# A change to a kernel

A Trainium2 kernel in raw Bass. Each change is traced through the code before it is run; then its result is given, and at the end why.

## The inputs

From the reference program:

~~~python
kernel_name = 'mk_metaformer_d4_conv_nhwc256_r4_f9f41d'
~~~

The reference program's inputs, by name, type and shape:

~~~text
x: float32 [2, 16, 16, 64]
L0_conv_in_proj_w: float32 [64, 256]
L0_conv_conv_w: float32 [128, 128, 3, 3]
L0_conv_conv_b: float32 [128]
L0_conv_xproj_w: float32 [192, 128]
L0_conv_dt_w: float32 [4, 128, 16]
L0_conv_dt_b: float32 [4, 128]
L0_conv_A_logs: float32 [4, 128, 16]
L0_conv_Ds: float32 [4, 128]
L0_conv_out_proj_w: float32 [128, 64]
L0_ffn_Wr: float32 [64, 8]
L0_ffn_br: float32 [8]
L0_ffn_ln_g: float32 [8, 64]
L0_ffn_ln_b: float32 [8, 64]
L0_ffn_W1: float32 [8, 64, 256]
L0_ffn_b1: float32 [8, 256]
L0_ffn_W2: float32 [8, 256, 64]
L0_ffn_b2: float32 [8, 64]
L1_conv_qkv_w: float32 [192, 64]
L1_conv_qkv_b: float32 [192]
L1_conv_proj_w: float32 [64, 64]
L1_conv_proj_b: float32 [64]
L1_conv_rpb: float32 [8, 13, 13]
L1_ffn_Wg: float32 [64, 8]
L1_ffn_bg: float32 [8]
L1_ffn_W1: float32 [8, 64, 256]
L1_ffn_b1: float32 [8, 256]
L1_ffn_W2: float32 [8, 256, 64]
L1_ffn_b2: float32 [8, 64]
L2_conv_W1: float32 [64, 16]
L2_conv_b1: float32 [16]
L2_conv_W2: float32 [16, 36]
L2_conv_b2: float32 [36]
L2_ffn_gate_w: float32 [64, 8]
L2_ffn_gate_b: float32 [8]
L2_ffn_w1: float32 [8, 64, 256]
L2_ffn_b1: float32 [8, 256]
L2_ffn_w2: float32 [8, 256, 64]
L2_ffn_b2: float32 [8, 64]
L3_conv_W: float32 [64, 64]
L3_ffn_gate_w: float32 [64, 16]
L3_ffn_gate_b: float32 [16]
L3_ffn_w1: float32 [16, 64, 128]
L3_ffn_w2: float32 [16, 64, 128]
L3_ffn_w3: float32 [16, 128, 64]
~~~

## The kernel

This version passes the check below. Parts that the changes do not touch are left out, as marked.

~~~python
from contextlib import ExitStack
import concourse.bass as bass
from concourse import mybir
import numpy as np
ALU = mybir.AluOpType
ACT = mybir.ActivationFunctionType
F32 = mybir.dt.float32
BF16 = mybir.dt.bfloat16
X_AXIS = mybir.AxisListType.X
P = 128
BATCH, SIDE, CH = 2, 16, 64
TOKENS = BATCH * SIDE * SIDE
# ... lines 13 to 15 left out
IMAGES, HALF, TPI = BATCH, TOKENS // BATCH, TOKENS // BATCH // P
# ... lines 17 to 22 left out
SEQ = SIDE * SIDE
PAIRS_PER_DIR = GROUPS * PER_GROUP // 2
# ... lines 25 to 27 left out
HEADS, HEAD_CH, WIN = 8, 8, 7
KEY_ROWS = 11
KEYS = KEY_ROWS * SIDE
KEY_HALF = KEYS // 2
KEY_ROW0 = [0, 5]
HEAD_SCALE = float(HEAD_CH) ** -0.5
UNITS = TB * HEADS
HEAD_PAIRS = HEADS // 2
TAPS, INV_GROUPS, INV_HID = 9, 4, 16
# ... lines 37 to 41 left out
NORMS = [(n, im) for n in range(1, 6) for im in range(IMAGES)] + [(6, 0), (7, 0), (6, 1), (7, 1)]
# ... lines 43 to 52 left out
TURNS = [turn for both in COPIED_AT for turn in both]
BC_AT = [PAIRS_PER_DIR * k + ii for k in range(DIRS - 1) for ii in (3, 5)]
def image_of(i):
    return (i - WHOLE) // UNITS_PER_IMAGE if i >= WHOLE else None
# ... lines 57 to 67 stand in the diff
    ctx = ExitStack()
    with ctx:
        def sb(name, shape, dt=F32):
            return ctx.enter_context(nc.sbuf_tensor(name, shape, dt))
        def sem(name):
            return ctx.enter_context(nc.semaphore(name))
        ps = ctx.enter_context(nc.psum_tensor("ps", [P, 8, BANK], F32))
        def bank(i):
            return ps[:, i, :]
# ... lines 77 to 84 left out
        def turn_bank(n, im):
            if n == 0:
                return bank(im)
            if (n, im) == (1, 0):
                return bank(7)
            if (n, im) == (1, 1):
                return bank(6)
            if (n, im) in ((4, 1), (5, 0)):
                return bank(7)
            if (n, im) == (7, 0):
                return bank(3)
            return bank(0)
# ... lines 97 to 102 left out
        def four_bank(im, q, t=0):
# ... lines 104 to 106 left out
        def img(v, im):
            return v[:, HALF * im:HALF * im + HALF]
        def of_image(im):
            return range(TPI * im, TPI * im + TPI)
        def norm_no(n, im):
            return NORMS.index((n, im)) + 1 if n else 0
# ... lines 113 to 128 left out
        def col(name, i=0):
            o = COLS_AT[name][0] + i
            return cols[:, o:o + 1]
        def colv(name):
            o, n = COLS_AT[name]
            return cols[:, o:o + n]
# ... lines 135 to 139 left out
        xt = sb("xt", [P, TOKENS])
# ... lines 141 to 148 left out
        aexp = sb("aexp", [P, 64])
        aneg = sb("aneg", [P, 64])
        w_out = sb("w_out", [P, CH])
        idle = sb("idle", [P, 512], BF16)
# ... lines 153 to 158 stand in the diff
        w_i1 = sb("w_i1", [P, INV_HID])
        w_i2 = sb("w_i2", [P, 5, P])
        w_pt = sb("w_pt", [P, CH])
        arena = sb("arena", [P, ARENA])
# ... lines 163 to 181 left out
        hid = view(0, 16 * HALF).rearrange("p (r l) -> p r l", l=HALF)
        yb = view(4096, 8 * HALF).rearrange("p (q l) -> p q l", l=HALF)
# ... lines 184 to 190 left out
        qf = view(0, 1024).rearrange("p (a l) -> p a l", a=2)
        kf = view(1024, 1024).rearrange("p (a l) -> p a l", a=2)
        sm = view(5120, 16 * KEYS).rearrange("p (r k) -> p r k", r=16)
        pr = view(7936, 16 * KEYS).rearrange("p (r k) -> p r k", r=16)
# ... lines 195 to 210 left out
        mx = sb("mx", [P, UNITS]); nmx = sb("nmx", [P, UNITS]); rsum = sb("rsum", [P, UNITS]); rrec = sb("rrec", [P, UNITS])
        load = {n: sem("l_" + n) for n in LOADS}
        dve_step, pool_step = sem("dve_step"), sem("pool_step")
        spread_var, unscale_ready, half_ready = sem("spread_var"), sem("unscale_ready"), sem("half_ready")
        var_ready, rstd_ready, ln_ready = sem("var_ready"), sem("rstd_ready"), sem("ln_ready")
        xt_padded, w_i2_padded = sem("xt_padded"), sem("w_i2_padded")
        xt_ps, resid = [sem("xt_ps_0"), sem("xt_ps_1")], sem("resid")
        xt_sb = [sem("xt_sb_act"), sem("xt_sb_dve")]
        zeroed = sem("zeroed")
        prep_ps, fdt_ps, aexp_ready, aneg_ready = sem("prep_ps"), sem("fdt_ps"), sem("aexp_ready"), sem("aneg_ready")
        fdt_sb, bias_seen, w1_scaled = sem("fdt_sb"), sem("bias_seen"), sem("w1_scaled")
        xi_ps, z_ps, xp_ready, conv_ps, u0_ready = sem("xi_ps"), sem("z_ps"), sem("xp_ready"), sem("conv_ps"), sem("u0_ready")
        zs_ready = sem("zs_ready")
        rev_ps, u_ready, dts_ps, delta_ready = sem("rev_ps"), sem("u_ready"), sem("dts_ps"), sem("delta_ready")
        delta_u_ready = [sem(f"delta_u_{k}") for k in range(DIRS)]
        u_back_ready = sem("u_back_ready")
        b1f_ready, hc_last = sem("b1f_ready"), sem("hc_last")
        bc_ps, bc_sb, diag_ready = sem("bc_ps"), sem("bc_sb"), sem("diag_ready")
        first_cols_zero, bias_half = sem("first_cols_zero"), sem("bias_half")
        dspread, uspread, exp_done = sem("dspread"), sem("uspread"), sem("exp_done")
        mul_done, scan_done, hc_done, sum_done = sem("mul_done"), sem("scan_done"), sem("hc_done"), sem("sum_done")
        gated_ready, proj_ps = sem("gated_ready"), sem("proj_ps")
        logits, gap, gap_act, count_read = (sem(n) for n in ("logits", "gap", "gap_act", "count_read"))
        hid_ps, hid_ready, y_ready, y_turned, comb = (sem(n) for n in ("hid_ps", "hid_ready", "y_ready", "y_turned", "comb"))
        yb_act, yb_dve = sem("yb_act"), sem("yb_dve")
        acc_ready, gate_ready, last_four = sem("acc_ready"), sem("gate_ready"), sem("last_four")
        logits_read = sem("logits_read")
        oh_ready, count_ps = sem("oh_ready"), sem("count_ps")
        pool_mul, copied_ps, copied_sb = sem("pool_mul"), sem("copied_ps"), sem("copied_sb")
# ... lines 240 to 246 stand in the diff
        def high(v2d):
            return v2d.bitcast(BF16).rearrange("p (l two) -> p l two", two=2)[:, :, 1]
        def tiles(v, n=TB):
            return v.rearrange("p (t e) -> p t e", t=n)
        def spread_last(v, n):
            return v.unsqueeze(2).to_broadcast([v.shape[0], v.shape[1], n])
        def probs_copy(eng, u):
            eng.wait_ge(pt_ps, u + 1)
# ... lines 255 to 262 stand in the diff
        def segments(v):
            return v.rearrange("p s (j l) -> p (s j) l", l=SEQ)
        def states_of(i):
            h = states[i % STATE_SLOTS]
# ... lines 267 to 270 left out
        def token_row(i, v):
# ... lines 272 to 274 left out
            return img(bc[:, k, v], image_of(i)).unsqueeze(1).to_broadcast([P, 4, SEQ])
# ... lines 276 to 281 left out
        def delta_u(eng, k):
            if k == 2:
                eng.wait_ge(u_ready, 1)
            elif k:
                eng.wait_ge(u_back_ready, 1 + k // 2)
            eng.wait_ge(delta_ready, k + 1)
            eng.tensor_tensor(dd[:, k, 1], dd[:, k, 0], u[:, k], ALU.mult).then_inc(delta_u_ready[k], 1)
# ... lines 289 to 292 left out
        def _(sp):
            def get(name, dst, src):
                sp.dma_start(dst, src).then_inc(load[name], 16)
# ... lines 296 to 313 left out
            get("rpb", bias[:], d["rpb"])
# ... lines 315 to 326 left out
            for im in range(IMAGES):
                sp.wait_ge(resid, len(NORMS) + 1 + im)
# ... lines 329 to 332 left out
        def _(pool):
            def norm_scale(n, im):
                tt = slice(TPI * im, TPI * im + TPI)
                pool.wait_ge(var_ready, norm_no(n, im) + 1)
                pool.tensor_tensor(rstd[:, 0, tt], ve[:, 0, tt], mhalf[:, 0, tt], ALU.pow).then_inc(rstd_ready, 1)
# ... lines 338 to 343 left out
            pool.memset(xt[:], 0.0).then_inc(xt_padded, 1)
# ... lines 345 to 354 left out
            def times_b_on_pool(n):
# ... lines 356 to 361 left out
                pool.tensor_tensor(states_of(j), inputs, token_row(j, 0), ALU.mult).then_inc(pool_mul, 1)
            delta_u(pool, 2)
            for i in range(PAIRS - HC_ON_DVE):
# ... lines 365 to 367 left out
                elif i % PAIRS_PER_DIR == 0:
# ... lines 369 to 371 left out
                if i == PAIRS - 3:
                    norm_scale(1, 0)
# ... lines 374 to 376 left out
                pool.tensor_tensor(hc_of(i), states_of(i), token_row(i, 1), ALU.mult).then_inc(hc_done, 1)
# ... lines 378 to 383 left out
            def last_quarter():
                i = PAIRS - 1
                pool.wait_ge(sum_done, (i - HC_SLOTS) // 2 + 1)
                pool.wait_ge(scan_done, PAIRS)
                pool.tensor_tensor(hc_of(i)[:, 3], states_of(i)[:, 3], img(bc[:, DIRS - 1, 1], 1), ALU.mult).then_inc(hc_done, 1)
            last_quarter()
            norm_scale(1, 1)
# ... lines 391 to 403 stand in the diff
            sums = [0]
            def summed(ins):
                sums[0] += 1
                ins.then_inc(acc_ready, 1)
# ... lines 408 to 414 left out
            norm_scale(7, 1)
# ... lines 416 to 441 left out
        def _(act):
            act.wait_ge(xt_padded, 1)
            def turned(n):
                m = P if n % 2 else CH
                act.wait_ge(xt_ps[0], n + 1)
                act.activation(xt[0:m, 0:HALF], turn_bank(n, 0)[0:m, 0:HALF], ACT.Copy).then_inc(xt_sb[0], 1)
            act.preload_act_table(ACT.Exp)
            turned(0)
            act.wait_ge(prep_ps, 1)
            act.activation(aexp[:], bank(4)[:, 0:64], ACT.Exp).then_inc(aexp_ready, 1)
            act.wait_ge(aexp_ready, 1)
            act.activation(aneg[:], aexp[:], ACT.Copy, scale=-1.0).then_inc(aneg_ready, 1)
            act.preload_act_table(ACT.Silu)
# ... lines 455 to 460 stand in the diff
            for k in range(DIRS):
                act.wait_ge(dts_ps, k + 1)
                act.activation(dd[:, k, 0], bank(k), ACT.Softplus, bias=col("dt_b", k)).then_inc(delta_ready, 1)
            act.preload_act_table(ACT.Exp)
            def bc_copy(q):
                act.wait_ge(bc_ps, q + 1)
                act.activation(bc[:, q // 2, q % 2], bank(7), ACT.Copy).then_inc(bc_sb, 1)
            def input_copy(turn):
# ... lines 469 to 472 left out
                act.activation(copied[n % 2][:, s], bank(7), ACT.Copy).then_inc(copied_sb, 1)
            def decays(i):
# ... lines 475 to 477 left out
                if i >= WHOLE:
                    for s in range(2):
                        act.wait_ge(dspread, tiles_done(i) + 3 + s)
                        for j in range(2):
# ... lines 482 to 484 left out
                            act.activation(a, a, ACT.Exp, scale=aneg[:, q:q + 1]).then_inc(exp_done, 1)
                    return
                for s, (g, m) in enumerate(pair_tiles[i]):
# ... lines 488 to 490 left out
                    act.activation(a, a, ACT.Exp, scale=aneg[:, q:q + 1]).then_inc(exp_done, 1)
            decays(0)
            bc_copy(1)
            for i in range(1, PAIRS):
                k, ii = divmod(i, PAIRS_PER_DIR)
                decays(i)
                if i == 1:
                    act.wait_ge(rev_ps, 1)
                    act.activation(u[:, 1], bank(7), ACT.Copy).then_inc(u_back_ready, 1)
                if i == 2:
                    act.wait_ge(u_back_ready, 1)
                    act.activation(grid(u[:, 3]), columns_first(u[:, 1]), ACT.Copy).then_inc(u_back_ready, 1)
# ... lines 503 to 506 left out
                if i >= PAIRS - 4:
# ... lines 508 to 510 left out
                    act.activation(o, o, ACT.Copy, scale=col("ln_g", p)).then_inc(w1_scaled, 1)
            def attended(im):
                act.wait_ge(pv, HEAD_PAIRS * im + HEAD_PAIRS)
                act.activation(at[:, im], bank(7), ACT.Copy).then_inc(at_sb, 1)
            def experts(f, im, func):
                stage = IMAGES * f + im
                base = 16 * stage
                for j in range(16):
                    act.wait_ge(hid_ps, base + j + 1)
                    p, q = divmod(j, 4)
                    blk = 4 * p + 2 * (q % 2) + q // 2
                    b1 = b1f[:, blk:blk + 1] if f == 0 else col(f"b1_{f}", blk)
                    if stage == 2 and j == 4:
                        attended(1)
                    act.activation(hid[:, j], hid_bank(stage, j)[:, 0:HALF], func, bias=b1).then_inc(hid_ready, 1)
                    if j == (11 if stage == 0 else 5 if stage == 1 else 3):
                        second_gate(f, im)
                    if j == 7:
                        biased_output(f, im, 0)
                    if j == 11 and stage == 0:
                        biased_output(f, im, 1)
                    if j == 11 and im == 1:
                        turned(LN_OF_FFN[f] + 1)
                biased_output(f, im, 2)
                if im == 0:
                    biased_output(f, im, 3)
            def biased_output(f, im, p):
                act.wait_ge(y_ready, 4 * (IMAGES * f + im) + p + 1)
                act.activation(yb[:, p], bank(y_bank(IMAGES * f + im, p))[:, 0:HALF], ACT.Identity, bias=col(f"b2_{f}", p)).then_inc(yb_act, 1)
            def second_gate(f, im):
                act.wait_ge(gap, IMAGES * f + im + 1)
                if f != 2:
                    tt = slice(TPI * im, TPI * im + TPI)
                    act.activation(th[:, tt], m2[:, tt], ACT.Tanh, scale=-0.5).then_inc(gap_act, 1)
                else:
                    ee = slice(16 * im, 16 * im + 16)
                    act.activation(ex[:, ee], dl[:, ee], ACT.Exp).then_inc(gap_act, 1)
            turned(1)
            act.preload_act_table(ACT.Gelu)
            act.wait_ge(b1f_ready, 1)
# ... lines 551 to 556 stand in the diff
                    act.activation(img(kf[:, a], im), bank(7 if im else 4)[:, HALF * a:HALF * a + HALF], ACT.Identity,
                                   bias=col("k_b", a)).then_inc(k_sb, 1)
            keys(0)
            for v in range(IMAGES * HEAD_PAIRS):
# ... lines 561 to 563 left out
                for unit in range(4 * v, 4 * v + 4):
                    act.activation(pr[:, unit % 16], sm[:, unit % 16], ACT.Exp, bias=nmx[:, unit:unit + 1],
                                   accum_out=rsum[:, unit:unit + 1]).then_inc(prob, 1)
                if v == 1:
# ... lines 568 to 578 stand in the diff
            act.preload_act_table(ACT.Exp)
            act.wait_ge(zeroed, 4)
            def involution(im):
                act.wait_ge(xt_sb[im], 5)
                act.activation(xpp[0:CH, im, 1:SIDE + 1, 1:SIDE + 1], square_of(img(xt[0:CH], im)), ACT.Copy).then_inc(pad_ready, 1)
                act.wait_ge(ih_ps, im + 1)
                act.activation(img(ih, im)[0:INV_HID], bank(1)[0:INV_HID, 0:HALF], ACT.Identity,
                               bias=col("b_i1")[0:INV_HID]).then_inc(ih_sb, 1)
            involution(0)
            involution(1)
            turned(5)
            experts(2, 0, ACT.Relu)
            experts(2, 1, ACT.Relu)
            act.preload_act_table(ACT.Silu)
            turned(7)
            def output_copy(im, q):
                act.wait_ge(y_ready, 24 + 4 * im + q + 1)
                act.activation(yb[:, 2 * q:2 * q + 2], bank(5 + q % 2).rearrange("p (g l) -> p g l", g=2), ACT.Copy).then_inc(yb_act, 1)
# ... lines 597 to 611 left out
        def _(pe):
            def keep_warm(n, into=5):
                for _ in range(n):
                    pe.matmul(bank(into), idle[:, 0:P], idle[:], start=True, stop=True)
            def turn(n, im):
                m = P if n % 2 else CH
                for t in of_image(im):
                    pe.wait_ge(ln_ready, t + 1 if n == 0 else TPI * norm_no(n, im) + TPI + t % TPI + 1)
                    last = pe.transpose(turn_bank(n, im)[0:m, (t % TPI) * P:(t % TPI + 1) * P], xn[:, t, 0:m], ident)
                last.then_inc(xt_ps[im], 1)
            def turned(n, im):
                pe.wait_ge(xt_sb[im], n + 1)
# ... lines 624 to 627 left out
            keep_warm(11, 6)
# ... lines 629 to 639 left out
            for im in range(IMAGES):
                turned(0, im)
            pe.wait_ge(xt_padded, 1)
            pe.matmul(bank(1), w_in[:, 0:INNER], xt[:], start=True, stop=True).then_inc(xi_ps, 1)
            pe.matmul(bank(6), w_in[:, INNER:], xt[:], start=True, stop=True).then_inc(z_ps, 1)
# ... lines 645 to 677 left out
            def w1_block(f, blk):
                p, q = divmod(blk, 4)
                half, o = (q // 2, (2 * p + q % 2) * P) if f < 3 else (blk // 16, blk % 16 * P)
                return w1[f][CH * half:CH * half + CH, o:o + P]
            def bias_blocks(n):
# ... lines 683 to 686 left out
                half = n // 4
# ... lines 688 to 704 left out
            def spread_delta(i):
                if i >= WHOLE:
                    for j in range(2):
                        for s, (g, m) in enumerate(four_tiles[i][j]):
                            rows_ = slice(32 * g, 32 * g + 32)
                            src = img(dd[rows_, i // PAIRS_PER_DIR, 0], image_of(i))[:, 1:SEQ]
                            dst = decay_banks(i)[:, s, SEQ * j + 1:SEQ * j + SEQ]
                            pe.matmul(dst, spread[rows_, m], src, start=True, stop=True).then_inc(dspread, 1)
                    return
                for s, (g, m) in enumerate(pair_tiles[i]):
                    rows_ = slice(32 * g, 32 * g + 32)
                    src = dd[rows_, i // PAIRS_PER_DIR, 0].rearrange("p (b l) -> p b l", b=2)[:, :, 1:SEQ]
                    dst = decay_banks(i)[:, s].rearrange("p (b l) -> p b l", b=2)[:, :, 1:SEQ]
                    pe.matmul(dst, spread[rows_, m], src, start=True, stop=True).then_inc(dspread, 1)
# ... lines 719 to 743 left out
            def spread_to_copy(turn):
# ... lines 745 to 748 left out
                pe.wait_ge(bc_sb, 2 + sum(at < TURNS[turn] for at in BC_AT))
# ... lines 750 to 804 left out
            for i in range(PAIRS):
# ... lines 806 to 825 left out
                if k < DIRS - 1 and ii in (3, 5):
                    pe.wait_ge(copied_sb, sum(turn < i for turn in TURNS))
# ... lines 828 to 833 left out
            def logits_of(f, im):
                n = E_OF[f]
                for t in of_image(im):
                    last = pe.matmul(logits_bank(f, im)[:, (t % TPI) * n:(t % TPI + 1) * n], xt[:, t * P:(t + 1) * P], wr[f][:],
                                     start=True, stop=True)
                last.then_inc(logits, 1)
            def hidden(f, im, p):
                base = 16 * (IMAGES * f + im)
                for j in (4 * p, 4 * p + 2):
                    if j >= 4:
                        pe.wait_ge(hid_ready, base + j - 2)
                    elif base == 0 and j == 0:
                        pe.wait_ge(mul_done, products_by_dve(PAIRS - 1))
                    elif base == 0:
                        pe.wait_ge(scan_done, PAIRS - 1)
                    blk = 4 * p + (j % 4) // 2
                    pe.matmul(hid_bank(IMAGES * f + im, j)[:, 0:HALF], w1_block(f, blk), img(xt[0:CH], im), start=True, stop=True)\
                      .then_inc(hid_ps, 1)
                    pe.matmul(hid_bank(IMAGES * f + im, j + 1)[:, 0:HALF], w1_block(f, blk + 2), img(xt[CH:P], im), start=True, stop=True)\
                      .then_inc(hid_ps, 1)
            def down(f, im, p):
                stage = IMAGES * f + im
                base = 16 * stage
                if p == 2:
                    pe.wait_ge(yb_act, outputs_by_act(stage) + 1)
# ... lines 859 to 862 left out
                for q in range(4):
# ... lines 864 to 866 left out
                    last = pe.matmul(ps[o:o + CH, y_bank(stage, p), 0:HALF], w2[f][:, 4 * p + 2 * (q % 2) + q // 2], hid[:, j],
                                     start=(q < 2), stop=(q >= 2), skip_group_check=True)
                last.then_inc(y_ready, 1)
            def output_turn(f, im, p):
                stage = IMAGES * f + im
                if stage == 0:
                    pe.wait_ge(yb_act, p + 1)
                elif output_on_act(stage, p):
                    pe.wait_ge(yb_act, outputs_by_act(stage) + p // 2 + p % 2 + 1)
                else:
                    pe.wait_ge(yb_dve, outputs_by_dve(stage) + p // 2 + 1)
                if p == 0:
                    pe.wait_ge(logits_read, stage + 1)
                    if f == 2:
                        pe.wait_ge(count_read, im + 1)
                if p < 3 and 3 * stage + p:
                    pe.wait_ge(comb, 3 * stage + p)
                for t in range(TPI):
                    last = pe.transpose(bank(7 if p < 3 else 0)[:, t * P:(t + 1) * P], yb[:, p, t * P:(t + 1) * P], ident)
                last.then_inc(y_turned, 1)
# ... lines 887 to 895 left out
            def experts(f, im, ahead):
                n = LN_OF_FFN[f]
                stage = IMAGES * f + im
                got(f"wr_{f}", f"w2_{f}", f"w1_{f}")
                if im == 0 and stage != 2:
                    hidden(f, 0, 0)
                hidden(f, im, 1)
                if stage == 2:
                    attention_out(1)
                if f == 2:
                    position_count(im)
                down(f, im, 0)
                hidden(f, im, 2)
                if im == 0:
                    turn(n, 1)
                elif stage != 5:
                    turn(n + 1, 0)
                down(f, im, 1)
                if stage == 5:
                    turn(6, 0)
                output_turn(f, im, 0)
                if stage == 5:
                    project(0)
                hidden(f, im, 3)
                turned(n + im, 1 - im)
                if im == 0:
                    logits_of(f, 1)
# ... lines 923 to 930 stand in the diff
                    pe.wait_ge(resid, norm_no(7, 0))
                output_turn(f, im, 3)
            def attention_out(im):
                pe.wait_ge(at_sb, im + 1)
                if im:
                    pe.wait_ge(logits_read, 3)
                for a in range(2):
                    for t in range(TPI):
                        o = HALF * a + P * t
                        last = pe.matmul(bank(0)[:, t * CH:(t + 1) * CH], at[:, im, o:o + P], w_pr[:, a],
                                         start=(a == 0 and t == 0), stop=(a == 1 and t == TPI - 1), skip_group_check=True)
                last.then_inc(apr_ps, 1)
            def project(im):
                turned(6, im)
# ... lines 945 to 953 stand in the diff
                    last.then_inc(qk_ps, 1)
            def projected_values(im):
                if im:
                    pe.wait_ge(q_sb, 4)
                for t in of_image(im):
                    for kb in range(2):
                        k0 = im * SEQ + KEY_ROW0[t % 2] * SIDE + kb * KEY_HALF
                        o = (2 * (t % TPI) + kb) * CH
                        last = pe.matmul(bank(0 if im else 5)[0:KEY_HALF, o:o + CH], xt[:, k0:k0 + KEY_HALF], w_v[:], start=True, stop=True)
                last.then_inc(v_ps, 1)
            def pair(v):
                im, m = divmod(v, HEAD_PAIRS)
# ... lines 966 to 973 stand in the diff
                    k0 = im * SEQ + KEY_ROW0[t % 2] * SIDE
                    o = 256 * (t % TPI)
                    for i, h in enumerate(heads):
                        r, a = slice(32 * (h % 4), 32 * (h % 4) + 32), h // 4
                        last = pe.matmul(bank(1 + 2 * (v % 2) + i)[:, o:o + KEYS], qf[r, a, t * P:(t + 1) * P],
# ... lines 979 to 987 stand in the diff
                        for kb in range(2):
                            o = (2 * w + kb) * P
                            last = pe.transpose(bank(5 + u % 2)[0:KEY_HALF, o:o + P],
                                                pr[:, (TPI * u + w) % 16, kb * KEY_HALF:(kb + 1) * KEY_HALF], ident)
                    last.then_inc(pt_ps, 1)
            def values_of_four(v):
                im = v // HEAD_PAIRS
                if v == 0:
                    pe.wait_ge(k_sb, 4)
                for i in range(2):
                    pe.wait_ge(pt_sb[i], v + 2)
                for w in range(TPI):
                    for kb in range(2):
                        for n in range(2):
                            for i, h in enumerate(pair(v + n)[1]):
                                o, c = 32 * (h % 4), HALF * (h // 4) + P * w
# ... lines 1004 to 1008 left out
            turned(1, 0)
# ... lines 1010 to 1022 left out
            output_turn(0, 0, 0)
# ... lines 1024 to 1026 left out
            turned(1, 1)
            logits_of(0, 1)
            output_turn(0, 0, 1)
            pe.wait_ge(yb_act, 3)
            hidden(0, 1, 0)
# ... lines 1032 to 1048 stand in the diff
                    scores(v + 2)
                if v == 1:
                    projected_values(1)
                if v == HEAD_PAIRS + 1:
                    pe.wait_ge(v_sb, 2)
                if v and v % 2 == 0:
# ... lines 1055 to 1063 stand in the diff
            logits_of(1, 0)
            got("wr_1", "w2_1", "w1_1")
            hidden(1, 0, 0)
            values_of_four(IMAGES * HEAD_PAIRS - 2)
            def involution_hidden(im):
                got("w_i1")
                pe.matmul(bank(1)[0:INV_HID, 0:HALF], w_i1[:], img(xt, im), start=True, stop=True).then_inc(ih_ps, 1)
            experts(1, 0, lambda: hidden(1, 1, 0))
            experts(1, 1, lambda: involution_hidden(0))
            got("w_i2")
            def tap_weights(im):
                pe.wait_ge(ih_sb, im + 1)
                for r in range(5):
                    m = P if r < 4 else CH
                    pe.matmul(bank(2 + r)[0:m, 0:HALF], w_i2[:, r, 0:m], img(ih, im), start=True, stop=True).then_inc(wq_ps, 1)
# ... lines 1079 to 1089 left out
            keep_warm(2, 7)
# ... lines 1091 to 1093 left out
            turned(4, 1)
# ... lines 1095 to 1100 left out
            turned(5, 0)
# ... lines 1102 to 1104 left out
            experts(2, 0, lambda: hidden(2, 1, 0))
            experts(2, 1, lambda: turn(7, 0))
            turned(7, 0)
            got("wr_3", "w2_3", "w1_3")
            def gates(im, jj):
# ... lines 1110 to 1113 left out
                for j in (2 * jj, 2 * jj + 1):
                    o = HALF * (j % 2)
                    pe.matmul(bank(a)[:, o:o + HALF], w1_block(3, j), img(xt[0:CH], im), start=True, stop=True)
                    last = pe.matmul(bank(a + 1)[:, o:o + HALF], w1_block(3, 16 + j), img(xt[CH:P], im), start=True, stop=True)
                last.then_inc(hid_ps, 1)
            def down_four(im, q):
                base = 96 + 8 * im
                if q >= 2:
                    pe.wait_ge(yb_act, outputs_by_act(IMAGES * 3) + 4 * im + q - 1)
                for p in (2 * q, 2 * q + 1):
                    pe.wait_ge(hid_ready, base + p + 1)
                    for side in range(2):
                        o = CH * side
                        last = pe.matmul(ps[o:o + CH, 5 + q % 2, HALF * (p % 2):HALF * (p % 2) + HALF], w2[3][:, 2 * p + side],
                                         hid[:, 2 * p + side], start=True, stop=True, skip_group_check=True)
                last.then_inc(y_ready, 1)
            def four_turned(im, q):
                pe.wait_ge(yb_act, outputs_by_act(IMAGES * 3) + 4 * im + q + 1)
# ... lines 1132 to 1137 left out
                elif q == 2 and im:
# ... lines 1139 to 1143 left out
                for t in range(TPI):
                    for g in range(2):
                        last = pe.transpose(four_bank(im, q, t)[:, HALF * t + P * g:HALF * t + P * g + P],
# ... lines 1147 to 1190 left out
        def _(dve):
# ... lines 1192 to 1200 left out
            def norm(n, im):
                src = x[:, n]
# ... lines 1203 to 1210 left out
                if n == 1:
                    dve.tensor_scalar(ve[:, 0, tt], mv[:, tt, 1], 1.0 + EPS[1], EPS[1] * EPS[1], ALU.mult, ALU.add).then_inc(var_ready, 1)
# ... lines 1213 to 1229 left out
            def turned(n):
                m = P if n % 2 else CH
                dve.wait_ge(xt_ps[1], n + 1)
                dve.tensor_copy(xt[0:m, HALF:], turn_bank(n, 1)[0:m, 0:HALF]).then_inc(xt_sb[1], 1)
# ... lines 1234 to 1277 left out
            def times_b(i):
# ... lines 1279 to 1285 left out
                dve.tensor_tensor(states_of(i), inputs if i < WHOLE else segments(inputs), token_row(i, 0), ALU.mult).then_inc(mul_done, 1)
            def add(n, im, src, sem_, count):
# ... lines 1288 to 1291 left out
            def gate_states(im):
                dve.wait_ge(sum_done, PAIRS // 2 if im else (WHOLE + UNITS_PER_IMAGE) // 2)
                dve.wait_ge(zs_ready, 1)
                dve.tensor_tensor(img(gated, im), img(bank(6), im), img(zs, im), ALU.mult).then_inc(gated_ready, 1)
            times_b(1)
            times_b(0)
            for i in range(PAIRS):
# ... lines 1299 to 1303 left out
                if i == PAIRS - 4:
                    dve.wait_ge(bias_seen, 1)
                    dve.tensor_tensor(b1f[:], bank(7)[:, 0:16], colv("b1_0"), ALU.add).then_inc(b1f_ready, 1)
# ... lines 1307 to 1317 left out
                dve.tensor_tensor_scan(h, decay_banks(i).rearrange("p s l -> p (s l)"), h,
                                       0.0, ALU.mult, ALU.add).then_inc(scan_done, 1)
            last_c = img(bc[:, DIRS - 1, 1], 1).unsqueeze(1).to_broadcast([P, 2, SEQ])
            for i in range(PAIRS - HC_ON_DVE, PAIRS):
                dve.wait_ge(scan_done, i + 1)
                dve.wait_ge(sum_done, (i - HC_SLOTS) // 2 + 1)
                dve.tensor_tensor(hc_of(i)[:, 0:2], states_of(i)[:, 0:2], last_c, ALU.mult).then_inc(hc_last, 1)
                dve.tensor_tensor(hc_of(i)[:, 2], states_of(i)[:, 2], img(bc[:, DIRS - 1, 1], 1), ALU.mult).then_inc(hc_last, 1)
# ... lines 1326 to 1383 left out
            def router_weights(f, im):
# ... lines 1385 to 1389 left out
                if f == 2:
                    dve.wait_ge(count_ps, im + 1)
                    dve.scalar_tensor_tensor(out=c2[:, ee], in0=bank(7)[:, 64:64 + n], scalar=float(CAPACITY), in1=oh1[:, ee],
                                             op0=ALU.is_le, op1=ALU.mult).then_inc(count_read, 1)
                    dve.wait_ge(count_read, im + 1)
                    link(dve.tensor_tensor(tiles(ww[:, ee], TPI), tiles(c2[:, ee], TPI), spread_last(i2[:, tt], e_n), ALU.mult))
                else:
                    dve.wait_ge(gap_act, stage + 1)
                    mark(dve.tensor_scalar(wa[:, tt], th[:, tt], 0.5, 0.5, ALU.mult, ALU.add))
                    link(dve.tensor_scalar(wc[:, tt], th[:, tt], -0.5, 0.5, ALU.mult, ALU.add))
                    mark(dve.tensor_tensor(tiles(wr1[:, ee], TPI), tiles(oh1[:, ee], TPI), spread_last(wa[:, tt], e_n), ALU.mult))
                    link(dve.tensor_tensor(tiles(wr2[:, ee], TPI), tiles(oh2[:, ee], TPI), spread_last(wc[:, tt], e_n), ALU.mult))
                    link(dve.tensor_tensor(ww[:, ee], wr1[:, ee], wr2[:, ee], ALU.add))
            def biased_output(f, im, p):
                dve.wait_ge(y_ready, 4 * (IMAGES * f + im) + p + 1)
                dve.tensor_scalar(yb[:, p], bank(y_bank(IMAGES * f + im, p))[:, 0:HALF], col(f"b2_{f}", p), None, ALU.add).then_inc(yb_dve, 1)
            added = [None] * TPI
            def weigh(f, im, src, e, out_, first, end, done):
                n, e_n = LN_OF_FFN[f], E_OF[f]
                for t in range(TPI):
                    in0 = src[:, t]
                    w = ww[:, n_weight(f, im, t, e):n_weight(f, im, t, e) + 1]
                    if not first:
                        dve.wait_ge(*added[t])
                        ins = dve.scalar_tensor_tensor(out=out_[:, t], in0=in0, scalar=w, in1=out_[:, t], op0=ALU.mult, op1=ALU.add)
                    elif f == 2:
                        ins = dve.tensor_scalar(out_[:, t], in0, w, None, ALU.mult)
                    else:
                        ins = dve.scalar_tensor_tensor(out=out_[:, t], in0=in0, scalar=w, in1=x[:, n, TPI * im + t],
                                                       op0=ALU.mult, op1=ALU.add)
# ... lines 1420 to 1427 left out
            def combine(f, im, p):
# ... lines 1429 to 1433 left out
                for half in range(2):
                    src = bank(7 if p < 3 else 0)[:, 0:HALF].rearrange("p (t c) -> p t c", t=TPI)[:, :, CH * half:CH * half + CH]
                    if p < 3:
                        done = (comb, 3 * stage + p + 1)
                    elif f == 2:
# ... lines 1439 to 1441 left out
                    weigh(f, im, src, 2 * p + half, out_, p == 0 and half == 0, half == 1, done)
            def resid_no(n, im):
                return len(NORMS) + 1 + im if n == 8 else norm_no(n, im)
            def finish_tests(im):
# ... lines 1446 to 1449 left out
                mark(dve.tensor_scalar(nan_a[:, cc], y, FLT_MAX, 1.0e4, ALU.is_gt, ALU.mult))
                mark(dve.tensor_scalar(nan_b[:, cc], y, -FLT_MAX, -1.0e4, ALU.is_lt, ALU.mult))
                mark(dve.tensor_scalar(finite[:, cc], y, 0.0, 0.0, ALU.mult, ALU.is_equal))
# ... lines 1453 to 1462 left out
            def experts(f, im):
                n = LN_OF_FFN[f]
                if im == 0:
                    if f:
                        norm(n, 1)
                    normed_rows(n, 1)
                    router_second(f, 0)
                    turned(n)
                    router_weights(f, 0)
                else:
                    norm(n + 1, 0)
                    router_second(f, 1)
                    normed_rows(n + 1, 0)
                    router_weights(f, 1)
                outputs_weighed(f, im)
            def outputs_weighed(f, im):
                if f or im:
                    biased_output(f, im, 1)
                combine(f, im, 0)
                if f == 2 and im == 1:
                    add(6, 0, bank(0), proj_ps, 3)
                    norm(7, 0)
                    normed_rows(7, 0)
# ... lines 1486 to 1495 stand in the diff
            v_b = row("v_b")[0:KEY_HALF].unsqueeze(1).to_broadcast([KEY_HALF, 4, CH])
# ... lines 1497 to 1506 stand in the diff
                dve.wait_ge(zeroed, 2)
                dve.tensor_tensor(vz[:, 4 * im:4 * im + 4, :, 0:HEAD_CH],
                                  bank(0 if im else 5)[0:KEY_HALF, 0:HALF].rearrange("p (u h c) -> p u h c", u=4, h=HEADS),
                                  v_b.rearrange("p u (h c) -> p u h c", h=HEADS), ALU.add).then_inc(v_sb, 1)
            def masked_scores(v):
                im, m = divmod(v, HEAD_PAIRS)
                for i in range(2):
                    dve.wait_ge(score, 2 * v + i + 1)
                    for t in range(TPI):
# ... lines 1516 to 1518 left out
                        dve.tensor_tensor_reduce(sm[:, unit % 16], bank(1 + 2 * (v % 2) + i)[:, 256 * t:256 * t + KEYS],
                                                 bias[:, t, 2 * m + i], 1.0, -3.0e38, ALU.add, ALU.max, mx[:, unit:unit + 1])\
                           .then_inc(masked, 1)
                dve.wait_ge(masked, 4 * v + 4)
                dve.tensor_scalar(nmx[:, 4 * v:4 * v + 4], mx[:, 4 * v:4 * v + 4], -1.0, None, ALU.mult).then_inc(negmax, 1)
# ... lines 1524 to 1529 stand in the diff
                settle()
                dve.tensor_tensor(x[:, 3, tt], with_bias(im)[0], bank(0)[:, 0:TPI * CH].rearrange("p (t c) -> p t c", t=TPI), ALU.add)\
                   .then_inc(resid, 1)
# ... lines 1533 to 1540 left out
            turned(1)
            spread_variance(1)
            outputs_weighed(0, 0)
            experts(0, 1)
# ... lines 1545 to 1549 left out
            turned(2)
            inverse_sums(0)
            values_biased(0)
            for v in range(2, IMAGES * HEAD_PAIRS):
# ... lines 1554 to 1560 stand in the diff
                    for im in range(IMAGES):
                        xb, src = with_bias(im)
                        mark(dve.tensor_tensor(xb, src, pr_b, ALU.add))
                probs_copy(dve, 2 * (v - 2) + 1)
# ... lines 1565 to 1572 stand in the diff
            experts(1, 0)
            experts(1, 1)
            def lower_taps(im):
                dve.wait_ge(xt_sb[im], 5)
                dve.wait_ge(zeroed, 4)
                dve.tensor_copy(xpp[CH:P, im, 1:SIDE + 1, 0:SIDE], square_of(img(xt[0:CH], im))).then_inc(pad_ready, 1)
            def tap_products(im, *blocks):
                dve.wait_ge(pad_ready, 2 * im + 2)
                for r in blocks:
# ... lines 1582 to 1584 left out
                    for half, tap in enumerate(taps[:1] if whole else taps):
                        dy, dx = divmod(tap, 3)
                        rows_ = slice(0, P) if whole else slice(CH * half, CH * half + CH)
                        dx -= half
                        last = dve.tensor_tensor(square_of(img(prod[:, r], im)[rows_]), square_of(bank(2 + r)[rows_, 0:HALF]),
                                                 xpp[rows_, im, dy:dy + SIDE, dx:dx + SIDE], ALU.mult)
# ... lines 1591 to 1596 left out
            turned(4)
# ... lines 1598 to 1606 left out
            experts(2, 0)
            finish_tests(0)
            finish(0)
            experts(2, 1)
            def gate_mul(im, j):
                base = 96 + 8 * im
                dve.wait_ge(gate_ready, 8 * im + j + 1)
                dve.tensor_tensor(hid[:, 2 * j:2 * j + 2], gate[:, j % 2].rearrange("p (q l) -> p q l", q=2),
                                  bank(2 + 2 * (j % 2)).rearrange("p (q l) -> p q l", q=2), ALU.mult).then_inc(hid_ready, 1)
            def weighted_four(im, q):
# ... lines 1617 to 1619 left out
                dve.tensor_tensor(four[im][q].rearrange("p (t e c) -> p t e c", t=TPI, e=4),
                                  four_bank(im, q).rearrange("p (t e c) -> p t e c", t=TPI, e=4), w, ALU.mult)\
                   .then_inc(comb if q < 3 else last_four, 1)
            def last_four_weighted():
# ... lines 1624 to 1627 left out
                for t in range(TPI):
                    w = ww[:, o + E_OF[3] * t + 12:o + E_OF[3] * t + 16].unsqueeze(2).to_broadcast([P, 4, CH])
                    dve.wait_ge(y_turned, 24 + 4 + 3 + t + 1)
                    mark(dve.tensor_tensor(by[:, t], four_bank(1, 3, t)[:, HALF * t:HALF * t + HALF].rearrange("p (e c) -> p e c", e=4),
                                           w, ALU.mult))
# ... lines 1633 to 1649 left out
            turned(6)
# ... lines 1651 to 1701 left out
        for half, tap in enumerate(taps):
# ... lines 1703 to 1720 left out
def lay_out(a):
# ... lines 1722 to 1737 left out
    half = xproj.shape[0] // 2
# ... lines 1739 to 1811 left out
~~~

## The check

Each version is built for the chip and then run in the instruction-level simulator with its race detector on. The run must end, and the outputs must be finite and agree with the reference within bounds. A version can fail by a data race, a semaphore race, a deadlock, NaN or inf, wrong values, a read of memory that it has not written, or a refusal by the build. The simulator fills memory that was never written with NaN and refuses most reads of bytes that still belong to an earlier tile.

## Change 1, to the kernel above

~~~diff
--- before.py
+++ after.py
@@ -57,11 +57,11 @@
 def tiles_done(i):
     return 2 * min(i, WHOLE) + 4 * max(i - WHOLE, 0)
 def outputs_by_act(stage):
-    return 2 * stage + (stage + 1) // 2 + min(stage, 1)
+    return sum(output_on_act(before, p) for before in range(stage) for p in range(4))
 def outputs_by_dve(stage):
-    return 2 * stage - (stage + 1) // 2 - min(stage, 1)
+    return 4 * stage - outputs_by_act(stage)
 def output_on_act(stage, p):
-    return p % 2 == 0 or stage == 0 or (stage % IMAGES == 0 and p == 3)
+    return p % 2 == 0 or stage == 0 or (p == 3 and (stage == 1 or stage % IMAGES == 0))
 def products_by_dve(i):
     return sum(p not in ON_POOL for p in range(i + 1))
 def build(nc, d, out):
@@ -153,6 +153,7 @@
         wr = [sb(f"wr_{f}", [P, E_OF[f]]) for f in range(4)]
         b1f = sb("b1f", [P, 16])
         w_qk = sb("w_qk", [P, 4, P])
+        q_bias = sb("q_bias", [P, 2])
         w_v = sb("w_v", [P, CH])
         w_pr = sb("w_pr", [P, 2, CH])
         bias = sb("bias", [P, 2, HEADS, KEYS])
@@ -240,7 +241,7 @@
         qk_ps, v_ps, q_sb, k_sb, v_sb = (sem(n) for n in ("qk_ps", "v_ps", "q_sb", "k_sb", "v_sb"))
         score, masked, negmax, prob, pt_ps, pt_sb, pv = (sem(n) for n in ("score", "masked", "negmax", "prob", "pt_ps", "pt_sb", "pv"))
         inverse, normed, apr_ps = (sem(n) for n in ("inverse", "normed", "apr_ps"))
-        at_sb = sem("at_sb")
+        at_sb, q_bias_ready = sem("at_sb"), sem("q_bias_ready")
         ih_ps, ih_sb, pad_ready, wq_ps, prod_ready, inv_ps = (sem(n) for n in ("ih_ps", "ih_sb", "pad_ready", "wq_ps", "prod_ready", "inv_ps"))
         stored, y_summed = sem("stored"), sem("y_summed")
         block = ctx.enter_context(nc.Block())
@@ -255,8 +256,8 @@
             if u >= 4:
                 eng.wait_ge(pv, u // 2 - 1)
             src, dst = bank(5 + u % 2)[0:KEY_HALF], pt[:, u % 4]
-            if u % 2 == 0:
-                eng.activation(dst, src, ACT.Copy).then_inc(pt_sb[0], 1)
+            if u % 2 == 0 or u == 2 * IMAGES * HEAD_PAIRS - 3:
+                eng.activation(dst, src, ACT.Copy).then_inc(pt_sb[u % 2], 1)
             else:
                 eng.tensor_copy(dst, src).then_inc(pt_sb[1], 1)
         pt_sb = [sem("pt_sb_act"), sem("pt_sb_dve")]
@@ -391,13 +392,11 @@
             unscaled(1)
             norm_scale(2, 0)
             norm_scale(2, 1)
-            for v in range(IMAGES * HEAD_PAIRS):
-                if v == IMAGES * HEAD_PAIRS - 1:
-                    norm_scale(3, 0)
+            for v in range(IMAGES * HEAD_PAIRS - 1):
                 pool.wait_ge(inverse, v + 1)
                 w = pr[:, 4 * (v % 4):4 * (v % 4) + 4]
                 pool.tensor_tensor(w, w, spread_last(rrec[:, 4 * v:4 * v + 4], KEYS), ALU.mult).then_inc(normed, 1)
-            for n, im in NORMS[5:-1]:
+            for n, im in NORMS[4:-1]:
                 norm_scale(n, im)
             def by_expert(im, q):
                 return four[im][q].rearrange("p (t e c) -> p t e c", t=TPI, e=4)
@@ -455,6 +454,7 @@
             act.wait_ge(z_ps, 1)
             act.activation(zs, bank(6), ACT.Silu).then_inc(zs_ready, 1)
             act.wait_ge(load["cols"], 16)
+            act.activation(q_bias[:], colv("q_b"), ACT.Copy, scale=HEAD_SCALE).then_inc(q_bias_ready, 1)
             act.wait_ge(conv_ps, 1)
             act.activation(u[:, 0], bank(3), ACT.Silu, bias=col("conv_b")).then_inc(u0_ready, 1)
             act.preload_act_table_set("softplus")
@@ -551,6 +551,12 @@
             experts(0, 0, ACT.Gelu)
             experts(0, 1, ACT.Gelu)
             act.preload_act_table(ACT.Exp)
+            biased_output(0, 1, 3)
+            act.wait_ge(q_bias_ready, 1)
+            act.wait_ge(qk_ps, 1)
+            for a in range(2):
+                act.activation(img(qf[:, a], 0), bank(3)[:, HALF * a:HALF * a + HALF], ACT.Identity, bias=q_bias[:, a:a + 1],
+                               scale=HEAD_SCALE).then_inc(q_sb, 1)
             def keys(im):
                 act.wait_ge(qk_ps, 2 * im + 2)
                 for a in range(2):
@@ -568,11 +574,10 @@
                     keys(1)
                 if v == HEAD_PAIRS + 1:
                     attended(0)
-                if v == IMAGES * HEAD_PAIRS - 1:
-                    act.preload_act_table(ACT.Gelu)
                 if v >= 1:
                     probs_copy(act, 2 * v - 2)
-            turned(3)
+            probs_copy(act, 2 * IMAGES * HEAD_PAIRS - 3)
+            act.preload_act_table(ACT.Gelu)
             probs_copy(act, 2 * IMAGES * HEAD_PAIRS - 2)
             experts(1, 0, ACT.Gelu)
             experts(1, 1, ACT.Gelu)
@@ -923,8 +928,12 @@
                 down(f, im, 2)
                 output_turn(f, im, 1)
                 down(f, im, 3)
-                ahead()
-                output_turn(f, im, 2)
+                if stage == 1:
+                    output_turn(f, im, 2)
+                    ahead()
+                else:
+                    ahead()
+                    output_turn(f, im, 2)
                 if im == 0:
                     pe.wait_ge(logits_read, stage + 2)
                 if stage == 5:
@@ -945,9 +954,9 @@
                 for t in of_image(im):
                     last = pe.matmul(bank(0)[:, (t % TPI) * CH:(t % TPI + 1) * CH], xt[:, t * P:(t + 1) * P], w_pt[:], start=True, stop=True)
                 last.then_inc(proj_ps, 1)
-            def queries_keys(im):
+            def queries_keys(im, *sides):
                 got("w_qk")
-                for w in range(2):
+                for w in sides:
                     for a in range(2):
                         last = pe.matmul(bank(7 * w if im else 3 + w)[:, HALF * a:HALF * a + HALF], w_qk[:, 2 * w + a], img(xt, im),
                                          start=True, stop=True)
@@ -966,8 +975,10 @@
                 return im, (2 * m, 2 * m + 1)
             def scores(v):
                 im, heads = pair(v)
-                pe.wait_ge(q_sb, 2 * im + 2)
-                pe.wait_ge(k_sb, 2 * im + 2)
+                m = v % HEAD_PAIRS
+                ready = 1 if m == 0 else 2
+                pe.wait_ge(q_sb, 2 * im + ready)
+                pe.wait_ge(k_sb, 2 * im + ready)
                 if v >= 2:
                     pe.wait_ge(masked, 4 * (v - 1))
                 for t in of_image(im):
@@ -979,9 +990,9 @@
                                          kf[r, a, k0:k0 + KEYS], start=True, stop=True)
                         if t % TPI == TPI - 1:
                             last.then_inc(score, 1)
-            def probs_turn(v):
+            def probs_turn(v, *halves):
                 pe.wait_ge(normed, v + 1)
-                for u in (2 * v, 2 * v + 1):
+                for u in (2 * v + half for half in halves):
                     if v:
                         pe.wait_ge(pt_sb[u % 2], v)
                     for w in range(TPI):
@@ -1032,17 +1043,18 @@
             output_turn(0, 0, 2)
             pe.wait_ge(logits_read, 2)
             output_turn(0, 0, 3)
-            experts(0, 1, lambda: queries_keys(0))
+            experts(0, 1, lambda: queries_keys(0, 0))
+            queries_keys(0, 1)
             got("w_v", "w_pr")
             projected_values(0)
             scores(0)
             scores(1)
             pe.wait_ge(comb, 3 * IMAGES)
-            keep_warm(9, 7)
+            keep_warm(5, 7)
             turn(2, 1)
             scores(2)
             turned(2, 1)
-            queries_keys(1)
+            queries_keys(1, 0, 1)
             pe.wait_ge(v_sb, 1)
             for v in range(IMAGES * HEAD_PAIRS):
                 if v and v + 2 < IMAGES * HEAD_PAIRS:
@@ -1055,9 +1067,10 @@
                     if v == HEAD_PAIRS + 2:
                         pe.wait_ge(at_sb, 1)
                     values_of_four(v - 2)
+                probs_turn(v, 0)
                 if v == IMAGES * HEAD_PAIRS - 1:
                     turn(3, 0)
-                probs_turn(v)
+                probs_turn(v, 1)
                 if v == HEAD_PAIRS + 1:
                     attention_out(0)
             turned(3, 0)
@@ -1486,10 +1499,8 @@
                 combine(f, im, 1)
                 if im == 0:
                     router_top(f, 1)
-                else:
+                elif f:
                     biased_output(f, im, 3)
-                if f == 0 and im == 1:
-                    queries(0)
                 combine(f, im, 2)
                 combine(f, im, 3)
             pr_b = row("pr_b").unsqueeze(1).to_broadcast([P, TPI, CH])
@@ -1497,10 +1508,11 @@
             def with_bias(im):
                 tt = slice(TPI * im, TPI * im + TPI)
                 return nan_a[:, P * im:P * im + P].rearrange("p (t c) -> p t c", t=TPI), x[:, 2, tt]
-            def queries(im):
+            def second_queries():
+                im = 1
                 dve.wait_ge(qk_ps, 2 * im + 1)
                 for a in range(2):
-                    dve.tensor_scalar(img(qf[:, a], im), bank(0 if im else 3)[:, HALF * a:HALF * a + HALF], col("q_b", a), HEAD_SCALE,
+                    dve.tensor_scalar(img(qf[:, a], im), bank(0)[:, HALF * a:HALF * a + HALF], col("q_b", a), HEAD_SCALE,
                                       ALU.add, ALU.mult).then_inc(q_sb, 1)
             def values_biased(im):
                 dve.wait_ge(v_ps, im + 1)
@@ -1524,6 +1536,14 @@
             def inverse_sums(v):
                 dve.wait_ge(prob, 4 * v + 4)
                 dve.reciprocal(rrec[:, 4 * v:4 * v + 4], rsum[:, 4 * v:4 * v + 4]).then_inc(inverse, 1)
+            def last_normalised():
+                v = IMAGES * HEAD_PAIRS - 1
+                dve.wait_ge(inverse, v + 1)
+                w = pr[:, 4 * (v % 4):4 * (v % 4) + 4]
+                dve.tensor_tensor(w, w, spread_last(rrec[:, 4 * v:4 * v + 4], KEYS), ALU.mult).then_inc(normed, 1)
+            def first_turned():
+                dve.wait_ge(xt_ps[0], 3 + 1)
+                dve.tensor_copy(xt[0:P, 0:HALF], turn_bank(3, 0)[0:P, 0:HALF]).then_inc(xt_sb[0], 1)
             def attended(im):
                 tt = slice(TPI * im, TPI * im + TPI)
                 dve.wait_ge(apr_ps, im + 1)
@@ -1554,7 +1574,7 @@
                 masked_scores(v)
                 inverse_sums(v - 1)
                 if v == 2:
-                    queries(1)
+                    second_queries()
                 if v == 3:
                     values_biased(1)
                 if v == 4:
@@ -1565,8 +1585,9 @@
             attended(0)
             norm(3, 0)
             inverse_sums(IMAGES * HEAD_PAIRS - 1)
+            last_normalised()
             normed_rows(3, 0)
-            probs_copy(dve, 2 * (IMAGES * HEAD_PAIRS - 2) + 1)
+            first_turned()
             probs_copy(dve, 2 * (IMAGES * HEAD_PAIRS - 1) + 1)
             router_top(1, 0)
             attended(1)
~~~

### Trace

**1. The hunks in order.**
- `outputs_by_act`, `outputs_by_dve` and `output_on_act`: stage 1 output 3 moves to ACT, so the `yb_act` and `yb_dve` counts change.
- `q_bias` is a new [P,2] SBUF tensor, and `q_bias_ready` a new semaphore.
- `probs_copy`: u = 2·8−3 = 13 moves to ACT, which increments `pt_sb[1]`.
- Pool: the normalising loop runs v = 0..6 instead of 0..7. `norm_scale(3,0)` moves behind it (`NORMS[4:-1]`).
- ACT: `q_bias` is computed early. Later come `biased_output(0,1,3)` and the image-0 queries from bank 3. `turned(3)` is removed, copy 13 added, and the Gelu preload moved.
- PE: stage 1 runs `output_turn 2` before `ahead`. `queries_keys` is split by side, `scores` gets smaller waits, `probs_turn` is split in halves around `turn(3,0)`, and `keep_warm` goes from 9 to 5.
- DVE: `biased_output(0,1,3)` and `queries(0)` are removed. `last_normalised` (pr, `normed`) and `first_turned` (xt, `xt_sb[0]`) are added, and copy 13 removed.

**2. Do the output counts agree?**
ACT takes 4 outputs in stage 0, 3 in stage 1 (p = 0, 2, 3), then 3, 2, 3, 2. The prefixes are 0, 4, 7, 10, 12, 15, 17, and the DVE prefixes are 0, 0, 1, 2, 4, 5, 7.
`output_turn(0,1,3)` waits `yb_act` at 4+1+1+1 = 7. ACT reaches 5 and 6 in `experts(0,1)` and 7 in the added `biased_output(0,1,3)`.
On DVE, `elif f:` skips output 3 of stage 1 and output 1 still gives `yb_dve` 1. The counts match.

**3. Can ACT's output 3 deadlock?**
It waits `y_ready` 8, which `down(0,1,3)` sends. PE first needs `output_turn 1`: `yb_dve` 1 and `comb` 4, neither of which depends on ACT's output 3.
`output_turn 2` needs `yb_act` 6 and `comb` 5, both earlier. No cycle forms here.

**4. Are the queries right?**
`q_bias` is q_b·HEAD_SCALE, and ACTIVATE computes func(scale·in + bias), so the result equals the old (x + q_b)·scale. ACT writes `q_bias` after `load["cols"]` and waits `q_bias_ready` before reading it. The width of `q_b` in `COLS_AT` is left out; `col("q_b", a)` with a = 0, 1 fits two columns.
`qk_ps` 1 comes from `queries_keys(0, 0)`, which PE issues after every `down` of stage 1. The Trainium skill's tensor-engine page says matmuls complete in program order, so `hid`, whose arena bytes `qf` reuses, has been read.
`keys(0)` waits 2, `second_queries` 3 and `keys(1)` 4. The four increments arrive in that order.

**5. Are the reduced `scores` waits enough?**
`scores(0)` uses heads 0 and 1, so a = 0. One increment of `q_sb` and one of `k_sb` cover it, and it writes banks 1 and 2.
`scores(1)` writes banks 3 and 4, which held queries and keys, and waits 2 and 2, after both reads. `scores(4)` waits 3 and 3 for a = 0.
`q_sb` now has two incrementers. DVE's come after `masked_scores(2)`, which needs `scores(2)`, which waited `q_sb` 2. ACT's two therefore come strictly first.

**6. `pt_sb[1]` has two incrementers. Can they swap?**
DVE does u = 1, 3, …, 11 (counts 1 to 6), ACT does u = 13, DVE does u = 15.
Copy 13 waits `pt_ps` 14, and PE's turn of u = 13 waited `pt_sb[1]` 6. Copy 15 waits `pt_ps` 16, behind a wait for 7. Each handover passes through a PE wait, so no swap is possible.

**7. `xt_sb[0]` gets a DVE increment as its fourth.**
ACT's third is long past. ACT's fifth, `turned(4)`, comes after PE's `turned(3, 0)`, which waits for 4. `first_turned` waits `xt_ps[0]` 4 and so follows `turn(3,0)`. This is ordered.

**8. `normed` now has two incrementers. Is the DVE one ordered after Pool's seventh?**
Pool gives 1 to 7, v = 6 being released by `pool.wait_ge(inverse, 7)`. DVE gives one more in `last_normalised`, whose only wait is `dve.wait_ge(inverse, 8)`. PE uses `pe.wait_ge(normed, v + 1)`, so v = 6 asks for 7.

DVE's own order near the end is `masked_scores(7)`, `inverse_sums(6)` (`inverse` 7), copy u = 11, `attended(0)`, `norm(3, 0)`, `inverse_sums(7)`, `last_normalised`. What each knows of `normed`:
- Copy 11 waits `pt_ps` 12, so PE passed `normed` 6, and `pv` 4, which is older.
- `attended(0)` waits `apr_ps` 1. PE issues that at v = 5, after `probs_turn(5, 1)`: again 6.
- `inverse_sums(7)` waits `prob` 32. ACT's exponentials for v = 7 follow copy u = 10, which needs `pt_ps` 11: again 6. Copy 12 comes after them.

**9. Does something else close it?**
`normed_rows(3, 0)` needs the rstd that Pool makes after its loop, which would imply seven. It stands after `last_normalised`, so it comes too late. `norm(3, 0)` feeds `var_ready`; its printed lines show no wait on Pool's result. The middle lines of `norm` and ACT lines 561 to 563 are left out, so a wait there is unseen. Reuse of `pr` slots 12 to 15 by v = 7 concerns the turns of v = 3 only.

So Pool's seventh and DVE's increment are unordered. With Pool slow on v = 6, `normed` goes 6 → 7 by DVE. PE's `probs_turn(6, 0)` would then transpose `pr` slots 8 to 11 while Pool is still multiplying them. The wait for 7 can be met by either engine's increment.

**10. Does timing hide it?**
Pool's multiply covers 704 elements. DVE meanwhile has copy 11, `attended(0)`, `norm` and another reciprocal, so Pool probably increments first and the numbers would come out right. That is duration, not order: the DVE increment follows no event implied by Pool's seventh.

**11. Remaining places.**
- Tail order: PE turns u = 14 after `normed` 8 and `pt_sb[0]` 7 (copy 12). `turn(3,0)` needs DVE's `normed_rows`, and u = 15 needs ACT's copy 13. No engine waits on a later item of its own queue, so there is no deadlock.
- `turn(3,0)` writes bank 0 after `attended(0)` has read it, through `ln_ready`.
- `last_normalised` waits `inverse` 8 before reading `rrec`, and `prob` 32 was already waited for.
- The new `q_bias` tensor holds 8 bytes per partition.

**12. Weighing.**
The counts, banks and query arithmetic close. The one open place is `normed`: two engines increment it, and the wait for 7 does not tell them apart. The expected failure is a semaphore race reported at that wait. The doubt lies in the unprinted lines and in how the detector treats an order that happens to come out right.

Verdict before the run: it fails with a semaphore race (chance of passing: 25 in 100).

### Result

The version failed with a semaphore race.

~~~text
SemaphoreRace: DVE (I-3193) increments semaphore 220:normed from 7 to 8 and is not ordered after PE (I-1944)'s wait for it >= 7, which can be met by Pool (I-262) (incremented it to 7) and also by this update: on hardware the wait may pass after either.
~~~

## Trying a fix

Step 8 found this fault: DVE's `last_normalised` takes `normed` from 7 to 8 knowing only Pool's sixth increment, so PE's wait for 7 before turning v = 6 can be met by either engine. The repair tried here orders DVE's increment after Pool's seventh.

~~~diff
--- before.py
+++ after.py
@@ -1540,4 +1540,5 @@
                 v = IMAGES * HEAD_PAIRS - 1
                 dve.wait_ge(inverse, v + 1)
+                dve.wait_ge(normed, v)
                 w = pr[:, 4 * (v % 4):4 * (v % 4) + 4]
                 dve.tensor_tensor(w, w, spread_last(rrec[:, 4 * v:4 * v + 4], KEYS), ALU.mult).then_inc(normed, 1)
~~~

With v = 7, DVE waits until `normed` is 7, which only Pool's seven increments can reach. Its own increment then follows every increment that PE's wait for 7 counts. Pool's seventh needs `inverse` 7, which DVE has already given, so no cycle arises. Counts and space stay unchanged. The remaining risk is a second fault behind the first, in left-out lines or in the other handovers between engines; the printed `pt_sb`, `xt_sb` and `q_sb` orders close. Chance of passing: 84 in 100.

The patched version passed the check.

The pass confirms that ordering DVE's increment after Pool's seventh removes the reported race and that no deadlock follows; the patched version was not run on a chip. The patch cures the fault and leaves both increments of the handover in place. It gives up one overlap: DVE's multiply for v = 7 can no longer start before Pool has finished v = 6. The new wait was tested together with the whole change.

## Why change 1 failed

The race detector's rule decides: an increment that a wait did not count is safe when ordered after the wait, or after the increments that the wait counted. The patch supplies the second. In the first passing kernel Pool made all eight increments in its own queue order.

A chip could be harmed: the Trainium skill's overview page says engines run in parallel and synchronise only through semaphores. In the simulated run Pool made 7 first; a bad order was not run.

The trace in hindsight. The forecast was right. Steps 8 and 9 decided it, by tracing DVE's waits to `normed` 6 and showing that `normed_rows(3, 0)` comes after `last_normalised`.

One detail of step 9 is false: `probs_turn(6, 0)` turns only u = 12, which is `pr` slots 8 and 9, since `(TPI * u + w) % 16` with two values of `w` gives 8 and 9. Slots 10 and 11 belong to u = 13 in `probs_turn(6, 1)`. Both halves wait for the same 7, so the verdict does not change.

Step 9 rested partly on the left-out middle of `norm` and the left-out ACT lines; the message shows that they do not supply the missing order. Step 10's guess that Pool increments first agrees with the message. The patched version keeps two incrementers on each of `normed`, `q_sb`, `pt_sb[1]` and `xt_sb[0]` and passes, which agrees with steps 5 to 7 for the last three.

To carry over. When the last trip of a loop moves to another engine but keeps the loop's semaphore, check that the new engine's increment is ordered after the waiter has passed the preceding count, or after the increments that make up that count, and not merely after its own inputs are ready.
